# Third slot one-hot of each group moved from VectorE to ScalarE in the edge phase, with its own semaphores and re-based counts

A Trainium2 kernel in raw Bass, reviewed for correctness before it was run.

## The reference

~~~python
import numpy as np
import jax
import jax.numpy as jnp
def _softmax(x, axis=-1):
    return jax.nn.softmax(x, axis=axis)
def _gelu(x):
    return jax.nn.gelu(x, approximate=True)
def _silu(x):
    return jax.nn.silu(x)
def _sigmoid(x):
    return jax.nn.sigmoid(x)
def _layernorm(x, axis=-1, eps=1e-05):
    m = jnp.mean(x, axis=axis, keepdims=True)
    v = jnp.var(x, axis=axis, keepdims=True)
    return (x - m) / jnp.sqrt(v + eps)
def _scatter_add(tgt, idx, src, axis=0):
    return tgt.at[idx].add(src)
def _segment_sum(src, seg, n):
    return jax.ops.segment_sum(src, seg, n)
kernel_name = 'mk_gnn_resnorm_d1_gnn_r8_b0dc7f'
def setup_inputs(seed: int=0):
    np.random.seed(seed)
    _w = jnp.asarray
    def _rec_inputs():
        import jax
        import jax.numpy as jnp
        _gk = jax.random.key(seed)
        x = -0.000202 + 1 * jax.random.normal(jax.random.fold_in(_gk, 1), (12500, 64), jnp.float32)
        src = jax.random.randint(jax.random.fold_in(_gk, 2), (200000,), 0, 12500, jnp.int32)
        dst = jax.random.randint(jax.random.fold_in(_gk, 3), (200000,), 0, 12500, jnp.int32)
        _o = jnp.argsort(dst, stable=True)
        src = src[_o]
        dst = dst[_o]
        return (x, src, dst)
    x, src, dst = _rec_inputs()
    def _L0_gnn_setup():
        import jax, jax.numpy as jnp
        import numpy as np
        N_NODES = 12500
        N_EDGES = 150000
        HID = 64
        N_LAYERS = 3
        GAMMA = -0.45
        ZETA = 1.05
        key = jax.random.key(seed)
        ks = jax.random.split(key, 8)
        s = 0.05
        return {'features': jax.random.normal(ks[0], (N_NODES, HID), jnp.float32), 'nb_W': jax.random.normal(ks[1], (N_LAYERS, HID, HID), jnp.float32) * s, 'nb_b': jnp.zeros((N_LAYERS, HID), jnp.float32), 'self_W': jax.random.normal(ks[2], (N_LAYERS, HID, HID), jnp.float32) * s, 'self_b': jnp.zeros((N_LAYERS, HID), jnp.float32), 'att1_W': jax.random.normal(ks[3], (N_LAYERS, 2 * HID, HID), jnp.float32) * s, 'att1_b': jnp.zeros((N_LAYERS, HID), jnp.float32), 'att2_W': jax.random.normal(ks[4], (N_LAYERS, HID, 1), jnp.float32) * s, 'att2_b': jnp.zeros((N_LAYERS, 1), jnp.float32), 'row': jax.random.randint(ks[5], (N_EDGES,), 0, N_NODES, jnp.int32), 'col': jax.random.randint(ks[6], (N_EDGES,), 0, N_NODES, jnp.int32)}
    _L0_gnn_all = _L0_gnn_setup()
    _L0_gnn_in = {k: v for k, v in _L0_gnn_all.items() if k in ('nb_W', 'nb_b', 'self_W', 'self_b', 'att1_W', 'att1_b', 'att2_W', 'att2_b')}
    del _L0_gnn_all
    return {'x': x, 'src': src, 'dst': dst, 'L0_gnn_nb_W': _L0_gnn_in['nb_W'], 'L0_gnn_nb_b': _L0_gnn_in['nb_b'], 'L0_gnn_self_W': _L0_gnn_in['self_W'], 'L0_gnn_self_b': _L0_gnn_in['self_b'], 'L0_gnn_att1_W': _L0_gnn_in['att1_W'], 'L0_gnn_att1_b': _L0_gnn_in['att1_b'], 'L0_gnn_att2_W': _L0_gnn_in['att2_W'], 'L0_gnn_att2_b': _L0_gnn_in['att2_b']}
def reference(x, src, dst, L0_gnn_nb_W, L0_gnn_nb_b, L0_gnn_self_W, L0_gnn_self_b, L0_gnn_att1_W, L0_gnn_att1_b, L0_gnn_att2_W, L0_gnn_att2_b):
    import jax
    import jax.numpy as jnp
    def _L0_gnn_ref(features, nb_W, nb_b, self_W, self_b, att1_W, att1_b, att2_W, att2_b, row, col):
        import jax, jax.numpy as jnp
        import numpy as np
        N_NODES = 12500
        N_EDGES = 150000
        HID = 64
        N_LAYERS = 3
        GAMMA = -0.45
        ZETA = 1.05
        n = features.shape[0]
        x = features
        out = features
        for l in range(N_LAYERS):
            f1 = jax.nn.relu(x[row] @ nb_W[l] + nb_b[l])
            f2 = jax.nn.relu(x[col] @ self_W[l] + self_b[l])
            h = jax.nn.relu(jnp.concatenate([f1, f2], axis=1) @ att1_W[l] + att1_b[l])
            log_alpha = (h @ att2_W[l] + att2_b[l])[:, 0]
            mask = jnp.clip(jax.nn.sigmoid(log_alpha) * (ZETA - GAMMA) + GAMMA, 0.0, 1.0)
            rowsum = jax.ops.segment_sum(mask, row, num_segments=n) + 1e-06
            d_inv_sqrt = jnp.clip(rowsum ** (-0.5), 0.0, 10.0)
            vals = mask * d_inv_sqrt[row] * d_inv_sqrt[col]
            x = jax.ops.segment_sum(vals[:, None] * x[col], row, num_segments=n)
            out = out + x
        return out
    x = _layernorm(x + _L0_gnn_ref(x, L0_gnn_nb_W, L0_gnn_nb_b, L0_gnn_self_W, L0_gnn_self_b, L0_gnn_att1_W, L0_gnn_att1_b, L0_gnn_att2_W, L0_gnn_att2_b, src, dst), axis=-1)
    return x
_drawn_inputs = setup_inputs
def setup_inputs(seed=0):
    import zlib
    import numpy as np
    out = dict(_drawn_inputs(seed))
    spreads = {'L0_gnn_nb_b': (0.0, 0.8),
     'L0_gnn_self_b': (0.0, 0.8),
     'L0_gnn_att1_b': (0.0, 0.8),
     'L0_gnn_att2_b': (0.0, 0.8)}
    factors = {'L0_gnn_nb_W': 8.0, 'L0_gnn_self_W': 8.0, 'L0_gnn_att1_W': 8.0, 'L0_gnn_att2_W': 8.0}
    for name, (base, spread) in spreads.items():
        noise = np.random.default_rng([zlib.crc32(name.encode()), seed]).standard_normal(out[name].shape)
        drawn = base * np.exp(spread * noise) if base else spread * noise
        out[name] = jnp.asarray(drawn.astype(out[name].dtype))
    for name, factor in factors.items():
        out[name] = (out[name] * factor).astype(out[name].dtype)
    return out
~~~

## The kernel before

This version passed the check below.

Parts that the change does not touch are left out, as marked.

~~~python
import math
from contextlib import ExitStack
import concourse.bass as bass
from concourse import mybir
F32 = mybir.dt.float32
BF16 = mybir.dt.bfloat16
I32 = mybir.dt.int32
ALU = mybir.AluOpType
ACT = mybir.ActivationFunctionType
AX = mybir.AxisListType
ds = bass.ds
GAMMA, ZETA = -0.45, 1.05
PARTS = 128
def ceil_div(a, b):
    return -(-a // b)
class Steps:
    def __init__(self, sem, base=0):
        self.sem, self.base, self.n = sem, base, 0
    def mark(self, instruction):
        self.n += 1
        return instruction.then_inc(self.sem, 1)
    def wait(self, engine):
        engine.wait_ge(self.sem, self.base + self.n)
def build(nc, x, src, dst, nb_W, nb_b, self_W, self_b, att1_W, att1_b, att2_W, att2_b, out):
    NODES, HID = x.shape
    EDGES = src.shape[0]
    LAYERS = nb_W.shape[0]
    U = 8
    GRP = 4
    BLOCKS = ceil_div(NODES, PARTS)
    NODE_STEPS = ceil_div(BLOCKS, 2 * GRP)
    NB = NODE_STEPS * 2 * GRP
    PIECES = 8 if NB % 8 == 0 else 2
    FULL = NODES // PARTS
    LAST = NODES - FULL * PARTS
    EC = EDGES // PARTS
    EREST = EDGES - EC * PARTS
    ECOLS = EC + (EREST > 0)
    TILES = ceil_div(EDGES + BLOCKS * PARTS, 8 * U * PARTS) * 8 * U
    GROUPS = TILES // U
    QUADS = TILES // (4 * U)
    K_STEPS = 3 * QUADS
    B_BODIES = QUADS // 2
    AHEAD = 8 * U
    COLS = 2048
    LANE_BITS, COL_BITS = 7, 11
    NONE = PARTS - 1
    BASE = 1 << 30
    COL_AT, BLOCK_AT = 8, 22
    HI_AT = COL_AT + LANE_BITS
    LAST_KEY = BASE | NONE << BLOCK_AT | PARTS
    assert ECOLS + BLOCKS <= COLS and TILES + AHEAD <= COLS and NODES < 1 << BLOCK_AT - COL_AT and BLOCKS < NONE
    ROUNDS = 9
    SLOTS = ROUNDS * U
    PARTS_OF = 3
    Q_COLS = PARTS_OF * HID
    OUT_COLS = 256
    RUNS = TILES + BLOCKS * (BLOCKS - 1)
    ALL_GROUPS = 2 * PARTS
    GROUP_EDGES = U * PARTS
    PICKS = SLOTS // 2
    CHUNK = PICKS // 3
    assert RUNS // (SLOTS + 1) <= GROUPS - QUADS and COLS == 2 * GROUP_EDGES and GROUPS % 2 == 0
    FAR = 200
    HIST_STEPS = ceil_div(BLOCKS, 2)
    TABLE = NB * PARTS
    def look_step(b, i):
        return b * 8 + (4 * (i // 3) + i % 3)
    TURNS = 2 * LANE_BITS + 1
# ... lines 70 to 77 left out
    with ctx:
        def sb(name, shape, dt):
            return ctx.enter_context(nc.sbuf_tensor(name, shape, dt))
        def sem(name):
            return ctx.enter_context(nc.semaphore(name))
# ... lines 83 to 86 left out
        qx_table = nc.dram_tensor("qx_table", (TABLE, 2 * HID), F32, kind="Internal").ap()
        y_table = nc.dram_tensor("y_table", (TABLE, HID), F32, kind="Internal").ap()
        kept_x = nc.dram_tensor("kept_x", (3 * QUADS * PARTS, U * HID), F32, kind="Internal").ap()
        col_rows = nc.dram_tensor("col_rows", (COLS, PARTS), BF16, kind="Internal").ap()
        sorted_keys = nc.dram_tensor("sorted_keys", (ALL_GROUPS, GROUP_EDGES), F32, kind="Internal").ap()
        node_rows = nc.dram_tensor("node_rows", (COLS, PARTS), I32, kind="Internal").ap()
        pick_rows_of = nc.dram_tensor("pick_rows_of", (PARTS // 2, 2, SLOTS), I32, kind="Internal").ap()
        slot_words = nc.dram_tensor("slot_words", (PARTS // 2, 2, 2 * SLOTS), I32, kind="Internal").ap()
        slot_lanes = nc.dram_tensor("slot_lanes", (PARTS // 2 * SLOTS, PARTS), BF16, kind="Internal").ap()
        row_hot = nc.dram_tensor("row_hot", ((3 * QUADS + 1) * PARTS, U * PARTS), BF16, kind="Internal").ap()
        look_hot = nc.dram_tensor("look_hot", ((K_STEPS + 2) * PARTS, U * PARTS), BF16, kind="Internal").ap()
# ... lines 98 to 109 left out
        eps = sb("eps", [PARTS, 1], F32)
        one = sb("one", [PARTS, 1], F32)
        minus_part = sb("minus_part", [PARTS, 1], F32)
        x_cur = sb("x_cur", [PARTS, NB, HID], F32)
        total = sb("total", [PARTS, NB, HID], F32)
# ... lines 115 to 131 left out
        EW = ECOLS + ECOLS % 2
# ... lines 133 to 181 left out
        def in_p3(shape, dt):
            n = math.prod(shape) * (2 if dt == F32 else 1)
            flat = p3[:, taken[0]:taken[0] + n]
            taken[0] += n
            flat = flat.bitcast(F32) if dt == F32 else flat
            return flat.rearrange("p (k m) -> p k m", m=shape[1])
        spare = onehots[:, :, :].rearrange("p k m -> p (k m)").bitcast(F32)
# ... lines 189 to 196 left out
        hot_in = [look_new[2]] + [sb(f"hot_in{c}", [PARTS, U * PARTS], BF16)[:, :] for c in (1, 2)]
        slot_in = [hot_in[1], hot_in[2], sb("slot_in2", [PARTS, U * PARTS], BF16)[:, :]]
        slot_hot = [k_hot[0][:, :, :].rearrange("p k m -> p (k m)").bitcast(BF16)[:, h * U * PARTS:(h + 1) * U * PARTS]
                    for h in range(2)]
        slot_word = sb("slot_word", [1, 2 * SLOTS], I32)
# ... lines 202 to 216 left out
        bank = [ctx.enter_context(nc.psum_tensor(f"bank{i}", [PARTS, 512], F32)) for i in range(4)]
        bank_q = ctx.enter_context(nc.psum_tensor("bank_q", [PARTS, 4 * 512], F32))
        bank += [bank_q[:, i * 512:(i + 1) * 512] for i in range(4)]
        q_parts = bank_q[:, :].rearrange("p (k c) -> p k c", c=OUT_COLS)
        bank_t = bank[0][:, :].bitcast(BF16).rearrange("p (k m) -> p k m", k=U)
        bank_p = [bank[2 + h][:, :].rearrange("p (k d) -> p k d", k=U) for h in range(2)]
        bank_r = bank[1]
        bank_d = [bank[4 + c][:, :].rearrange("p (k m) -> p k m", k=U // 2) for c in range(3)]
        s_rows, s_load = sem("s_rows"), sem("s_load")
        pool_go, pe_go, dve_go, sp_go = sem("pool_go"), sem("pe_go"), sem("dve_go"), sem("sp_go")
        s_iota, s_const, s_open = sem("s_iota"), sem("s_const"), sem("s_open")
        s_chain, s_hits, s_hitsum = sem("s_chain"), two("s_hits"), two("s_hitsum")
        s_hist, s_tiles, s_need = sem("s_hist"), sem("s_tiles"), sem("s_need")
        s_stage, s_turn, s_even, s_odd, s_lo, s_edges = (
            sem("s_stage"), sem("s_turn"), sem("s_even"), sem("s_odd"), sem("s_lo"), sem("s_edges"))
        t_table = sem("t_table")
        n_cur, n_w, q_hi, q_left, q_mid, q_lo, a_parts = (
            sem("n_cur"), sem("n_w"), sem("q_hi"), sem("q_left"), sem("q_mid"), four("q_lo"), sem("a_parts"))
        n_x, n_xt, n_xtc, n_f, n_fc, n_pq, n_q, n_xs = (
            sem("n_x"), sem("n_xt"), sem("n_xtc"), sem("n_f"), sem("n_fc"), sem("n_pq"), sem("n_q"), sem("n_xs"))
        n_qst = four("n_qst")
        a_got, a_add, a_kept, a_idx = ([sem(f"{name}{c}") for c in range(3)] for name in ("a_got", "a_add", "a_kept", "a_idx"))
        s_ranked, s_kk, s_place, s_scat, s_perm = sem("s_ranked"), sem("s_kk"), sem("s_place"), sem("s_scat"), sem("s_perm")
        s_nodes, s_nodest, s_slots, s_slotst, s_pickin, s_unpacked = (
            sem("s_nodes"), sem("s_nodest"), sem("s_slots"), sem("s_slotst"), sem("s_pickin"), sem("s_unpacked"))
        s_picked, s_lanes, s_lanest = [sem(f"s_picked{c}") for c in range(3)], sem("s_lanes"), sem("s_lanest")
        w_in, x_in, x_made, x_used = sem("w_in"), [sem(f"x_in{c}") for c in range(3)], sem("x_made"), two("x_used")
        a_hot, a_tr, a_trc, a_p, a_sum, a_sig, a_m3, a_row = (
            sem("a_hot"), sem("a_tr"), sem("a_trc"), sem("a_p"),
            sem("a_sum"), sem("a_sig"), sem("a_m3"), sem("a_row"))
        a_ch = sem("a_ch")
        m_rows, m_ch, m_sqrt, m_d, m_y, m_yst = (
            sem("m_rows"), sem("m_ch"), sem("m_sqrt"), sem("m_d"), sem("m_y"), sem("m_yst"))
        g_idx, g_got, g_w, g_o, g_acc = two("g_idx"), two("g_got"), sem("g_w"), sem("g_o"), sem("g_acc")
        a_colin, a_look, a_lookst, k_lookin, k_xin, k_o = (
            [sem(f"{name}{c}") for c in range(3)] for name in ("a_colin", "a_look", "a_lookst", "k_lookin", "k_xin", "k_o"))
        t_zero, a_hotst = sem("t_zero"), [sem(f"a_hotst{c}") for c in range(3)]
        k_hotin, k_cast = ([sem(f"{name}{c}") for c in range(3)] for name in ("k_hotin", "k_cast"))
        k_rows, k_sel, k_wt, k_xs, g_xs, k_acc = (
            sem("k_rows"), sem("k_sel"), sem("k_wt"), sem("k_xs"), sem("g_xs"),
            [sem(f"k_acc{c}") for c in range(3)])
        l_end, k_zero, a_away = sem("l_end"), sem("k_zero"), sem("a_away")
        f_ch, f_mid, f_sq, f_var, f_sqrt, f_out, f_done = (
            sem("f_ch"), sem("f_mid"), sem("f_sq"), sem("f_var"), sem("f_sqrt"), sem("f_out"), sem("f_done"))
        ROW_LOADS = 16 * (1 + (EREST > 0))
        loads = [0]
        GOT = 16 * U
        def slots_used(h):
            return (ROUNDS + 1) // 2 - h
        def of_step(s):
            return slice(s * 2 * GRP, (s + 1) * 2 * GRP) if isinstance(s, int) else ds(s * 2 * GRP, 2 * GRP)
        def stores(l, s):
            b, j = s
            return l * (NODE_STEPS // 4 + (j < NODE_STEPS % 4)) + b
        def node_done(l, k, s):
            return l * (2 * NODE_STEPS) + (s + (k * NODE_STEPS + 1))
        def piece(c):
            return slice(c * (NB // PIECES), (c + 1) * (NB // PIECES))
        def nth(l, quad, i):
            return l * (QUADS + (i % 3 == 2)) + (quad + (i // 3 + 1 + (i % 3 == 2)))
        def summed(l, quad, i):
            return k_o[i % 3], nth(l, quad, i)
        def joined(l, quad, i):
            return k_acc[i % 3], nth(l, quad, i)
        def ringed(l, quad, i):
            return l * (QUADS + (i % 3 < 2)) + (quad + (i // 3 + 1))
        def hot_there(l, quad, i):
            return l * (QUADS + (i % 3 == 0)) + (quad + (i // 3 + 1))
        def turned_out(n, q):
            return bank[q][:, :].rearrange("p (c m) -> p c m", m=PARTS)
        def turned_to(n, q):
            if n == TURNS - 1:
                return lanes.bitcast(F32).rearrange("p (m c) -> p c m", m=PARTS)[:, q * 4:(q + 1) * 4, :]
# ... lines 290 to 292 left out
        def _(sp):
# ... lines 294 to 341 left out
            sp.wait_ge(s_lanest, 96)
            sp.sem_inc(sp_go, 1)
            with sp.Fori(0, LAYERS) as l:
                for half in (slice(0, HID), slice(HID, 2 * HID)):
                    for k, w, a1 in ((0, self_W, att1_W[:, HID:2 * HID, :]), (1, nb_W, att1_W[:, 0:HID, :])):
                        for to, of in ((w_cur, w), (a1_cur, a1)):
                            sp.dma_start(to[half, k, half], of[ds(l, 1), :, :].rearrange("o k m -> (o k) m")).then_inc(n_w, 16)
                def store_step(s, b, j):
                    sp.wait_ge(n_q, node_done(l, 0, s))
                    sp.sem_inc(sp_go, 1)
                    sp.wait_ge(n_xs, l * NODE_STEPS + (s + 1))
                    sp.sem_inc(sp_go, 1)
                    sp.dma_start(qx_rows[:, of_step(s), :], got[j][:, :, :]).then_inc(n_qst[j], 16)
                with sp.Fori(0, NODE_STEPS // 4) as b:
                    for j in range(4):
                        store_step(b * 4 + j, b, j)
                for s in range(NODE_STEPS // 4 * 4, NODE_STEPS):
                    store_step(s, s // 4, s % 4)
                def load_columns(b, i):
                    c = i % 3
                    if not isinstance(b, int):
                        sp.wait_ge(a_lookst[c], (l * QUADS + (b + (i // 3))) * 16)
                        sp.sem_inc(sp_go, 1)
                    sp.dma_start(look_new[c], col_rows[ds((b * 4 + (4 * (i // 3) + c)) * U, U), :].rearrange("t e -> (t e)")
                                 .partition_broadcast(PARTS)).then_inc(a_colin[c], 16)
                def load_slots(b, r, made):
                    if made is not None:
                        sp.wait_ge(x_made, l * (ROUNDS * QUADS) + (b * ROUNDS + made))
                        sp.sem_inc(sp_go, 1)
                    sp.dma_start(slot_in[r % 3], slot_lanes[ds(b * SLOTS + r * U, U), :].rearrange("k e -> (k e)")
                                 .partition_broadcast(PARTS)).then_inc(x_in[r % 3], 16)
                for i in range(2):
                    load_columns(0, i)
                for c in (1, 2):
                    sp.wait_ge(k_cast[c], l * QUADS)
                    sp.sem_inc(sp_go, 1)
                with sp.Fori(0, QUADS) as b:
                    for j in range(3):
                        if j == 0:
                            sp.wait_ge(x_used[0], l * (slots_used(0) * QUADS) + b * slots_used(0))
                            sp.sem_inc(sp_go, 1)
                            sp.dma_start(slot_word[0:1, :], slot_words[ds(b, 1), 1, :]).then_inc(w_in, 16)
                            for r in range(3):
                                load_slots(b, r, 0 if r == 0 else None)
                        load_columns(b, j + 2)
                        sp.wait_ge(a_hot, l * (GROUPS + 2) + (b * 4 + (j + 1)))
                        sp.sem_inc(sp_go, 1)
                        sp.dma_start(row_hot[ds((b * 3 + j) * PARTS, PARTS), :],
                                     hot[j].rearrange("p k m -> p (k m)")).then_inc(a_hotst[j], 16)
                        if j < 2:
                            for r in (3 * j + 3, 3 * j + 4):
                                load_slots(b, r, r - 2)
                        sp.wait_ge(a_got[j], (l * QUADS + b + 1) * GOT)
                        sp.sem_inc(sp_go, 1)
                        sp.dma_start(kept_x[ds((b * 3 + j) * PARTS, PARTS), :].rearrange("p (k d) -> p k d", k=U),
                                     got[j][:, :, HID:2 * HID]).then_inc(a_kept[j], 16)
                        sp.wait_ge(a_look[j], l * QUADS + b + 1)
                        sp.sem_inc(sp_go, 1)
                        sp.dma_start(look_hot[ds((b * 3 + j) * PARTS, PARTS), :], look_new[j]).then_inc(a_lookst[j], 16)
                        if j < 2:
                            load_slots(b, 3 * j + 5, 3 * j + 3)
                def load_hot(b, i):
                    c = i % 3
                    if not isinstance(b, int):
                        sp.wait_ge(k_cast[c], hot_there(l, b, i - 3))
                        sp.sem_inc(sp_go, 1)
                    sp.dma_start(hot_in[c], row_hot[ds((b * 3 + i) * PARTS, PARTS), :]).then_inc(k_hotin[c], 16)
                def load_look(b, i):
                    sp.dma_start(look_t[i % 3].rearrange("p k m -> p (k m)"),
                                 look_hot[ds((b * 3 + i) * PARTS, PARTS), :]).then_inc(k_lookin[i % 3], 16)
                for c in range(3):
                    sp.wait_ge(a_lookst[c], (l + 1) * (16 * QUADS))
                    sp.sem_inc(sp_go, 1)
                    sp.wait_ge(a_colin[c], (l + 1) * (16 * (QUADS + (c < 2))))
                    sp.sem_inc(sp_go, 1)
                sp.wait_ge(a_p, (l + 1) * (GROUPS + 1))
                sp.sem_inc(sp_go, 1)
                sp.wait_ge(a_trc, (l + 1) * (GROUPS + 2))
                sp.sem_inc(sp_go, 1)
                for i in range(2):
                    load_look(0, i)
                for j in range(3):
                    sp.wait_ge(a_hotst[j], (l + 1) * (16 * QUADS))
                    sp.sem_inc(sp_go, 1)
                sp.wait_ge(x_made, (l + 1) * (ROUNDS * QUADS))
                sp.sem_inc(sp_go, 1)
                load_hot(0, 0)
                for c in range(PIECES):
                    sp.wait_ge(m_y, l * PIECES + (c + 1))
                    sp.dma_start(y_table.rearrange("(p b) d -> p b d", p=PARTS)[:, piece(c), :],
                                 x_cur[:, piece(c), :]).then_inc(m_yst, 16)
                for j in range(3):
                    sp.wait_ge(a_kept[j], (l + 1) * (16 * QUADS))
                    sp.sem_inc(sp_go, 1)
                with sp.Fori(0, B_BODIES) as b:
                    for i in range(6):
                        sp.wait_ge(k_rows, l * (2 * (K_STEPS + 2)) + (b * 6 + i) * 2)
                        sp.sem_inc(sp_go, 1)
                        load_look(b * 2, i + 2)
                        if i % 3 == 0:
                            load_hot(b * 2, i + 1)
                        if i % 3 != 2:
                            load_hot(b * 2, i + 2)
                        sp.wait_ge(*summed(l, b * 2, i - 3))
                        sp.sem_inc(sp_go, 1)
                        sp.dma_start(k_x[i % 3][:, :, :], kept_x[ds((b * 6 + i) * PARTS, PARTS), :]
                                     .rearrange("p (k d) -> p k d", k=U)).then_inc(k_xin[i % 3], 16)
            done = 0
            for c in range(PIECES):
                first, end = piece(c).start, min(piece(c).stop, FULL)
# ... lines 452 to 526 left out
        def _(pe):
# ... lines 528 to 564 left out
            with pe.Fori(0, LAYERS) as l:
                def turn_nodes(s, h):
                    pe.wait_ge(n_x, l * NODE_STEPS + (s + 1))
                    if not isinstance(s, int) or s >= 2:
                        pe.wait_ge(n_xtc, l * NODE_STEPS + (s - 1))
                    for i in range(GRP):
# ... lines 571 to 573 left out
                def first_product(k, s, h):
                    pe.wait_ge(n_xtc, l * NODE_STEPS + (s + 1))
                    if k or not isinstance(s, int) or s >= 2:
                        pe.wait_ge(n_fc, node_done(l, k, s) - 2)
                    mm(bank[2 + h][:, :], w_cur[:, k, :], p_all[:, of_step(s), :].rearrange("p b d -> p (b d)"),
                       start=True, stop=True).then_inc(n_f, 1)
                def second_product(k, s, h):
                    pe.wait_ge(n_fc, node_done(l, k, s))
                    if k or not isinstance(s, int) or s >= 2:
                        pe.wait_ge(n_q, node_done(l, k, s) - 2)
                    for i in range(GRP):
# ... lines 585 to 613 left out
                    last.then_inc(a_tr, 1)
                def clear(to):
                    return mm(to[:, :], zeros_b[:, 0:PARTS], zeros_b[:, :], start=True, stop=True, skip_group_check=True)
                def row_terms(h, g, *read):
                    pe.load(blk[h], block_of[0:1, ds(g * U, U)])
                    ids = [pe.snap(r, min_val=0, max_val=BLOCKS - 1) for r in blk[h]]
                    pe.wait_ge(a_trc, l * (GROUPS + 2) + (g + 1))
                    if read:
                        pe.wait_ge(*read)
                    for k in range(U):
                        p_block = p_all[:, ds(ids[k], 1), :].rearrange("p o d -> p (o d)")
                        if read:
                            last = mm(bank_p[h][:, k, :], onehot_t[h][:, k, :], p_block, start=True, stop=True)
                        else:
                            last = plus(q_parts[:, k, 0:HID], onehot_t[h][:, k, :], p_block)
                    last.then_inc(a_p, 1)
                def column_terms(b, j):
                    n = l * QUADS + b
                    if j == 0:
                        for i in range(4):
                            pe.wait_ge(q_lo[i], stores(l + 1, (0, i)))
                        pe.wait_ge(w_in, (n + 1) * 16)
                        pe.sem_inc(pe_go, 1)
                    for r in range(3 * j, 3 * j + 3):
                        pe.load(q_at + k_at, slot_word[0:1, 2 * U * r:2 * U * (r + 1)])
                        pe.wait_ge(x_made, n * ROUNDS + (r + 1))
                        for i in range(U):
                            of = pe.snap(q_at[i], min_val=0, max_val=(NB - 1) * Q_COLS)
                            to = pe.snap(k_at[i], min_val=0, max_val=(U - 1) * OUT_COLS)
                            last = plus(bank_q[:, ds(to, Q_COLS)],
                                        slot_hot[r % 2][:, i * PARTS:(i + 1) * PARTS],
                                        q3_flat[:, ds(of, Q_COLS)])
                        last.then_inc(x_used[r % 2], 1)
                turn_hot(0, 0)
                row_terms(0, 0, a_sum, l * GROUPS)
                turn_hot(1, 1)
                with pe.Fori(0, QUADS) as b:
                    for j in range(4):
                        g = b * 4 + j
                        if j == 2:
                            column_terms(b, j)
                            row_terms(1, g + 1)
                        else:
                            row_terms(1 - j % 2, g + 1, a_sum, l * GROUPS + g)
                        turn_hot((j + 2) % 4, g + 2)
                        if j == 0:
                            pe.wait_ge(a_sum, l * GROUPS + g)
                            for i in range(4):
                                clear(bank[4 + i])
                        if j < 2:
                            column_terms(b, j)
# ... lines 665 to 670 left out
                def pick_rows(b, i):
                    k = b * 3 + i
                    pe.wait_ge(k_lookin[i % 3], ringed(l, b, i) * 16)
                    for q in range(2):
                        n = 2 * i + q
                        if not isinstance(k, int) or n >= 3:
                            pe.wait_ge(k_sel, l * (2 * (K_STEPS + 1)) + b * 6 + (n - 2))
                        for e in range(U // 2):
# ... lines 679 to 713 left out
        def _(act):
# ... lines 715 to 720 left out
            with act.Fori(0, LAYERS) as l:
# ... lines 722 to 724 left out
                def hide(k, s, h):
                    act.wait_ge(n_f, node_done(l, k, s))
                    if k or not isinstance(s, int) or s >= 2:
                        act.wait_ge(n_pq, node_done(l, k, s) - 2)
                    a.activation(f_t[h], bank[2 + h][:, :], ACT.Relu, bias=bias_cur[:, k:k + 1]).then_inc(n_fc, 1)
                def split_middle(s, j):
                    act.wait_ge(q_left, l * NODE_STEPS + (s + 1))
                    a.copy(q3[:, of_step(s), 1, :], q_rest[j]).then_inc(q_mid, 1)
                def node_step(k, s, h, ahead, j=None):
                    hide(k, s, h)
                    if ahead > 1 and k == 0:
                        keep_nodes(s + 2, h)
                    if k == 0 and j is not None:
                        split_middle(s - 1, (j - 1) % 4)
                keep_nodes(0, 0)
                keep_nodes(1, 1)
                for k in range(2):
# ... lines 742 to 746 left out
                    if k == 0:
                        for s in range(NODE_STEPS):
                            node_step(k, s, s % 2, NODE_STEPS - 1 - s, s % 4 if s else None)
                        split_middle(NODE_STEPS - 1, (NODE_STEPS - 1) % 4)
                    else:
                        for s in range(2):
                            node_step(k, s, (k * NODE_STEPS + s) % 2, 2)
                        with act.Fori(1, NODE_STEPS // 2 - 1) as b:
                            for s in range(2):
                                node_step(k, b * 2 + s, (k * NODE_STEPS + s) % 2, 2)
                        for s in range(NODE_STEPS // 2 * 2 - 2, NODE_STEPS):
                            node_step(k, s, (k * NODE_STEPS + s) % 2, NODE_STEPS - 1 - s)
                def keep_turned(h, g, picked_up):
                    act.wait_ge(a_tr, l * (GROUPS + 2) + (g + 1))
                    act.wait_ge(a_p, l * (GROUPS + 1) + picked_up)
                    a.copy(onehot_t[h][:, :, :], bank_t).then_inc(a_trc, 1)
                def make_look(b, j):
                    act.wait_ge(a_colin[j], ringed(l, b, j) * 16)
                    a.activation(look_new[j], look_new[j], ACT.Abs, bias=minus_part[:, :]).then_inc(a_away, 1)
                    act.wait_ge(a_away, l * K_STEPS + b * 3 + (j + 1))
                    a.activation(look_new[j], look_new[j], ACT.Relu, bias=one[:, :], scale=-1.0).then_inc(a_look[j], 1)
                for j in range(4):
                    act.wait_ge(q_lo[j], stores(l + 1, (0, j)))
                keep_turned(0, 0, 0)
                keep_turned(1, 1, 0)
                with act.Fori(0, QUADS) as b:
                    for j in range(4):
                        g = b * 4 + j
                        act.wait_ge(a_sum, l * GROUPS + (g + 1))
                        a.activation(small[j % 2][:, 1, :], small[j % 2][:, 7, :], ACT.Exp, scale=-1.0).then_inc(a_sig, 1)
                        keep_turned(j % 2, g + 2, g + 1)
                        if j < 3:
                            make_look(b, j)
                        if j > 0:
                            to = j - 1
                            act.wait_ge(a_add[to], l * QUADS + (b + 1))
                            act.wait_ge(a_kept[to], (l * QUADS + (b + 1)) * 16)
                            a.copy(index[to][:, :], col_id[:, ds((g + 3) * U, U)]).then_inc(a_idx[to], 1)
                act.wait_ge(m_ch, l * 7 + 2)
                a.activation(stat[:, 0, :], rows_sum[:, :], ACT.Sqrt).then_inc(m_sqrt, 1)
                for j in range(2):
                    act.wait_ge(a_idx[j], (l + 1) * (QUADS + 1))
                    a.copy(index[j][:, :], col_id[:, (4 * j + 3) * U:(4 * j + 4) * U]).then_inc(g_idx[j], 1)
                def scale_rows(to, rows, by, signal):
                    for k in range(U):
                        last = a.activation(to[:, k, 0:HID], rows[:, k, 0:HID], ACT.Copy, scale=by(k))
                        if k % (U // 2) == U // 2 - 1:
                            last.then_inc(signal, 1)
                def cast_hot(b, i):
                    act.wait_ge(k_hotin[i % 3], hot_there(l, b, i) * 16)
                    if not isinstance(b, int):
                        act.wait_ge(*summed(l, b, i - 3))
                    a.copy(k_hot[i % 3].rearrange("p k m -> p (k m)"), hot_in[i % 3]).then_inc(k_cast[i % 3], 1)
                for j in range(3):
                    act.wait_ge(a_kept[j], (l + 1) * (16 * QUADS))
                for j in range(3):
                    act.wait_ge(a_hotst[j], (l + 1) * (16 * QUADS))
                cast_hot(0, 0)
                with act.Fori(0, B_BODIES) as b:
# ... lines 806 to 818 left out
            for c in range(PIECES):
# ... lines 820 to 822 left out
                act.wait_ge(f_var, c + 1)
                a.activation(stat[:, 2, some], stat[:, 1, some], ACT.Sqrt, bias=eps[:, :],
                             scale=1.0 / HID).then_inc(f_sqrt, 1)
        @block.vector
        def _(dve):
# ... lines 828 to 839 left out
            v.memset(eps[:, :], 1e-5)
            v.memset(one[:, :], 1.0)
            v.memset(band[:, 0:PARTS - 1], 0.0)
            v.memset(band[:, PARTS - 1:PARTS], 1.0)
# ... lines 844 to 848 left out
            link(v.tensor_copy(part_f[:, :], part_i[:, :]))
            v.tensor_scalar(minus_part[:, :], part_f[:, :], -1.0, None, ALU.mult)
            v.tensor_scalar(down, iota_f[:, :], -1.0, float(PARTS - 1), ALU.mult, ALU.add)
            v.tensor_scalar(ident_b[:, :], iota_f[:, :], part_f[:, :], None, ALU.is_equal)
# ... lines 853 to 930 left out
            for m in range(LANE_BITS):
                take_turned(2 * m)
                if m < LANE_BITS - 1:
                    negate(middle(n, m))
                else:
                    negate(keys[n % 2].rearrange("p (n m) -> p n m", m=PARTS)[:, :, PARTS // 2:PARTS])
                for bit in reversed(range(m + 1)):
# ... lines 938 to 985 left out
            link(v.tensor_tensor(pair[0], run_by, run_start, ALU.mult))
            for r in range(ROUNDS):
                eight = picks[:, 0, r * U:(r + 1) * U]
                link(v.max(eight, pair[r % 2]))
# ... lines 990 to 1006 left out
            USED = TILES + AHEAD
# ... lines 1008 to 1040 left out
            with dve.Fori(0, LAYERS) as l:
# ... lines 1042 to 1071 left out
                def build_hot(j, g, summed_up, stored):
# ... lines 1073 to 1075 left out
                    build_onehot(hot[j], row_lo[:, ds(g * U, U)]).then_inc(a_hot, 1)
                def build_slots(b, r):
                    h = r % 2
                    dve.wait_ge(x_in[r % 3], (l * (3 * QUADS) + (b * 3 + (r // 3 + 1))) * 16)
                    dve.wait_ge(x_used[h], l * (slots_used(h) * QUADS) + (b * slots_used(h) + r // 2))
                    v.tensor_scalar(slot_hot[h], slot_in[r % 3], part_f[:, :], None, ALU.is_equal).then_inc(x_made, 1)
                dve.wait_ge(s_lanest, 96)
                dve.wait_ge(n_qst[3], stores(l + 1, (0, 3)) * 16)
# ... lines 1084 to 1086 left out
                with dve.Fori(0, QUADS) as b:
                    for j in range(4):
                        h = j % 2
                        g = b * 4 + j
                        at = g * U
                        e = Steps(a_ch, (l * GROUPS + g) * 9)
                        sm, m3 = small[h], mask3[h]
                        if j < 3:
                            build_slots(b, 3 * j)
                            build_slots(b, 3 * j + 1)
                        build_hot((j + 2) % 4, g + 2, g, b + (j >= 2))
                        dve.wait_ge(a_p, l * (GROUPS + 1) + (g + 1))
                        terms = bank_p[h]
                        if j < 3:
                            dve.wait_ge(a_got[j], (l * QUADS + (b + 1)) * GOT)
                            v.tensor_tensor(terms, terms, got[j][:, :, 0:HID], ALU.add).then_inc(a_add[j], 1)
                            dve.wait_ge(a_add[j], l * QUADS + (b + 1))
                        else:
                            terms = hidden[h][:, :, :]
                            v.tensor_reduce(terms, q_parts[:, :, 0:Q_COLS].rearrange("p k (s d) -> p k d s", s=PARTS_OF),
                                            AX.X, ALU.add).then_inc(a_parts, 1)
                            dve.wait_ge(a_parts, l * QUADS + (b + 1))
                        link(v.scalar_tensor_tensor(out=hidden[h][:, :, :], in0=terms, scalar=0.0,
                                                    in1=a2_cur[:, :].unsqueeze(1).to_broadcast([PARTS, U, HID]),
                                                    op0=ALU.max, op1=ALU.mult), e)
                        link(v.tensor_reduce(sm[:, 0, :], hidden[h][:, :, :], AX.X, ALU.add), e)
                        if j < 3:
                            build_slots(b, 3 * j + 2)
                        v.tensor_scalar(sm[:, 7, :], sm[:, 0, :], b2_cur[:, :], -80.0, ALU.add,
                                        ALU.max).then_inc(a_sum, 1)
                        dve.wait_ge(a_sig, l * GROUPS + (g + 1))
                        link(v.tensor_scalar(sm[:, 5, :], sm[:, 1, :], 1.0, None, ALU.add), e)
                        link(v.reciprocal(sm[:, 6, :], sm[:, 5, :]), e)
                        link(v.tensor_scalar(sm[:, 2, :], sm[:, 6, :], ZETA - GAMMA, GAMMA, ALU.mult, ALU.add), e)
                        link(v.tensor_scalar(sm[:, 3, :], sm[:, 2, :], 0.0, 1.0, ALU.max, ALU.min), e)
                        v.tensor_copy(mask[:, ds(at, U)], sm[:, 3, :])
                        link(v.tensor_copy(m3[:, :, 0], sm[:, 3, :]), e)
                        link(v.tensor_tensor(sm[:, 4, :], sm[:, 3, :], m3[:, :, 0], ALU.subtract), e)
                        link(v.tensor_copy(m3[:, :, 1], sm[:, 4, :]), e)
                        v.tensor_tensor(m3[:, :, 2], sm[:, 4, :], m3[:, :, 1], ALU.subtract).then_inc(a_m3, 1)
                e = Steps(m_ch, l * 7)
                dve.wait_ge(m_rows, l + 1)
                sums = bank_r[:, 0:4 * NB].rearrange("p (b s) -> p b s", s=4)
                link(v.tensor_reduce(rows_sum[:, :], sums[:, :, 0:3], AX.X, ALU.add), e)
                e.mark(v.tensor_scalar(rows_sum[:, :], rows_sum[:, :], 1e-6, None, ALU.add))
                dve.wait_ge(m_sqrt, l + 1)
                link(v.reciprocal(stat[:, 1, :], stat[:, 0, :]), e)
                link(v.tensor_scalar(d_node[:, :], stat[:, 1, :], 10.0, None, ALU.min), e)
                d_wide = d_node[:, :].unsqueeze(2).to_broadcast([PARTS, NB, HID])
                link(v.tensor_copy(d3[:, 0, :], d_node[:, :]), e)
                link(v.tensor_tensor(stat[:, 2, :], d_node[:, :], d3[:, 0, :], ALU.subtract), e)
                link(v.tensor_copy(d3[:, 1, :], stat[:, 2, :]), e)
                v.tensor_tensor(d3[:, 2, :], stat[:, 2, :], d3[:, 1, :], ALU.subtract).then_inc(m_d, 1)
                def look_up(i, k, at):
                    for q in range(2):
                        dve.wait_ge(k_rows, l * (2 * (K_STEPS + 2)) + k * 2 + (q + 1))
                        if q == 0 and not isinstance(k, int):
                            dve.wait_ge(k_sel, l * (2 * (K_STEPS + 1)) + k * 2)
                        for e in range(q * (U // 2), (q + 1) * (U // 2)):
# ... lines 1146 to 1201 left out
            for c in range(PIECES + 1):
# ... lines 1203 to 1209 left out
                if c > 0:
                    some = piece(c - 1)
                    scale = stat[:, 0, some].unsqueeze(2).to_broadcast(wide)
                    dve.wait_ge(f_sq, c)
                    v.tensor_reduce(stat[:, 1, some], acc[:, some, :], AX.X, ALU.add).then_inc(f_var, 1)
                    dve.wait_ge(f_sqrt, c)
                    link(v.reciprocal(stat[:, 0, some], stat[:, 2, some]), e)
                    v.tensor_tensor(total[:, some, :], total[:, some, :], scale, ALU.mult).then_inc(f_out, 1)
NAMES = {"x": "x", "src": "src", "dst": "dst", "L0_gnn_nb_W": "nb_W", "L0_gnn_nb_b": "nb_b",
         "L0_gnn_self_W": "self_W", "L0_gnn_self_b": "self_b", "L0_gnn_att1_W": "att1_W",
         "L0_gnn_att1_b": "att1_b", "L0_gnn_att2_W": "att2_W", "L0_gnn_att2_b": "att2_b"}
def kernel(**inputs):
# ... lines 1222 to 1226 left out
    for name, arg in NAMES.items():
        a = np.ascontiguousarray(inputs[name])
        arrays[f"in_{arg}"] = a
        args[arg] = nc.dram_tensor(f"in_{arg}", a.shape, mybir.dt.from_np(a.dtype), kind="ExternalInput").ap()
    shape = inputs["x"].shape
    args["out"] = nc.dram_tensor("out_0", shape, F32, kind="ExternalOutput").ap()
# ... lines 1233 to 1236 left out
~~~

## The change

The edge phase builds nine slot one-hots per quad on VectorE, three for each of the first three groups. The change gives the third of each three to ScalarE, as `Relu(1 - |lane - p|)` in two activations, the form `make_look` already uses, so that VectorE reaches `a_sum` sooner. ScalarE reports on a new semaphore `x_third`, and `x_made` now counts only VectorE's six per quad. The helper `slots_made` gives the waits in SP and TensorE the right semaphore and value for each round.

~~~diff
--- before.py
+++ after.py
@@ -240,8 +240,9 @@
         s_nodes, s_nodest, s_slots, s_slotst, s_pickin, s_unpacked = (
             sem("s_nodes"), sem("s_nodest"), sem("s_slots"), sem("s_slotst"), sem("s_pickin"), sem("s_unpacked"))
         s_picked, s_lanes, s_lanest = [sem(f"s_picked{c}") for c in range(3)], sem("s_lanes"), sem("s_lanest")
         w_in, x_in, x_made, x_used = sem("w_in"), [sem(f"x_in{c}") for c in range(3)], sem("x_made"), two("x_used")
+        x_away, x_third = sem("x_away"), sem("x_third")
         a_hot, a_tr, a_trc, a_p, a_sum, a_sig, a_m3, a_row = (
             sem("a_hot"), sem("a_tr"), sem("a_trc"), sem("a_p"),
             sem("a_sum"), sem("a_sig"), sem("a_m3"), sem("a_row"))
         a_ch = sem("a_ch")
@@ -260,8 +261,11 @@
             sem("f_ch"), sem("f_mid"), sem("f_sq"), sem("f_var"), sem("f_sqrt"), sem("f_out"), sem("f_done"))
         ROW_LOADS = 16 * (1 + (EREST > 0))
         loads = [0]
         GOT = 16 * U
+        def slots_made(l, b, r):
+            n = l * QUADS + b
+            return (x_third, n * 3 + (r // 3 + 1)) if r % 3 == 2 else (x_made, n * 6 + (r // 3 * 2 + r % 3 + 1))
         def slots_used(h):
             return (ROUNDS + 1) // 2 - h
         def of_step(s):
             return slice(s * 2 * GRP, (s + 1) * 2 * GRP) if isinstance(s, int) else ds(s * 2 * GRP, 2 * GRP)
@@ -364,10 +368,15 @@
                         sp.sem_inc(sp_go, 1)
                     sp.dma_start(look_new[c], col_rows[ds((b * 4 + (4 * (i // 3) + c)) * U, U), :].rearrange("t e -> (t e)")
                                  .partition_broadcast(PARTS)).then_inc(a_colin[c], 16)
                 def load_slots(b, r, made):
-                    if made is not None:
-                        sp.wait_ge(x_made, l * (ROUNDS * QUADS) + (b * ROUNDS + made))
+                    if made == 0:
+                        sp.wait_ge(x_made, l * (6 * QUADS) + b * 6)
+                        sp.sem_inc(sp_go, 1)
+                        sp.wait_ge(x_third, l * (3 * QUADS) + b * 3)
+                        sp.sem_inc(sp_go, 1)
+                    elif made is not None:
+                        sp.wait_ge(*slots_made(l, b, made - 1))
                         sp.sem_inc(sp_go, 1)
                     sp.dma_start(slot_in[r % 3], slot_lanes[ds(b * SLOTS + r * U, U), :].rearrange("k e -> (k e)")
                                  .partition_broadcast(PARTS)).then_inc(x_in[r % 3], 16)
                 for i in range(2):
@@ -422,9 +431,11 @@
                     load_look(0, i)
                 for j in range(3):
                     sp.wait_ge(a_hotst[j], (l + 1) * (16 * QUADS))
                     sp.sem_inc(sp_go, 1)
-                sp.wait_ge(x_made, (l + 1) * (ROUNDS * QUADS))
+                sp.wait_ge(x_made, (l + 1) * (6 * QUADS))
+                sp.sem_inc(sp_go, 1)
+                sp.wait_ge(x_third, (l + 1) * (3 * QUADS))
                 sp.sem_inc(sp_go, 1)
                 load_hot(0, 0)
                 for c in range(PIECES):
                     sp.wait_ge(m_y, l * PIECES + (c + 1))
@@ -635,9 +646,9 @@
                         pe.wait_ge(w_in, (n + 1) * 16)
                         pe.sem_inc(pe_go, 1)
                     for r in range(3 * j, 3 * j + 3):
                         pe.load(q_at + k_at, slot_word[0:1, 2 * U * r:2 * U * (r + 1)])
-                        pe.wait_ge(x_made, n * ROUNDS + (r + 1))
+                        pe.wait_ge(*slots_made(l, b, r))
                         for i in range(U):
                             of = pe.snap(q_at[i], min_val=0, max_val=(NB - 1) * Q_COLS)
                             to = pe.snap(k_at[i], min_val=0, max_val=(U - 1) * OUT_COLS)
                             last = plus(bank_q[:, ds(to, Q_COLS)],
@@ -776,8 +787,14 @@
                         a.activation(small[j % 2][:, 1, :], small[j % 2][:, 7, :], ACT.Exp, scale=-1.0).then_inc(a_sig, 1)
                         keep_turned(j % 2, g + 2, g + 1)
                         if j < 3:
                             make_look(b, j)
+                            third, h = 3 * j + 2, j % 2
+                            act.wait_ge(x_in[2], (l * (3 * QUADS) + (b * 3 + (j + 1))) * 16)
+                            a.activation(slot_in[2], slot_in[2], ACT.Abs, bias=minus_part[:, :]).then_inc(x_away, 1)
+                            act.wait_ge(x_used[h], l * (slots_used(h) * QUADS) + (b * slots_used(h) + third // 2))
+                            act.wait_ge(x_away, l * (3 * QUADS) + (b * 3 + (j + 1)))
+                            a.activation(slot_hot[h], slot_in[2], ACT.Relu, bias=one[:, :], scale=-1.0).then_inc(x_third, 1)
                         if j > 0:
                             to = j - 1
                             act.wait_ge(a_add[to], l * QUADS + (b + 1))
                             act.wait_ge(a_kept[to], (l * QUADS + (b + 1)) * 16)
@@ -1109,10 +1126,8 @@
                         link(v.scalar_tensor_tensor(out=hidden[h][:, :, :], in0=terms, scalar=0.0,
                                                     in1=a2_cur[:, :].unsqueeze(1).to_broadcast([PARTS, U, HID]),
                                                     op0=ALU.max, op1=ALU.mult), e)
                         link(v.tensor_reduce(sm[:, 0, :], hidden[h][:, :, :], AX.X, ALU.add), e)
-                        if j < 3:
-                            build_slots(b, 3 * j + 2)
                         v.tensor_scalar(sm[:, 7, :], sm[:, 0, :], b2_cur[:, :], -80.0, ALU.add,
                                         ALU.max).then_inc(a_sum, 1)
                         dve.wait_ge(a_sig, l * GROUPS + (g + 1))
                         link(v.tensor_scalar(sm[:, 5, :], sm[:, 1, :], 1.0, None, ALU.add), e)
~~~

## The check

The check is the build for the chip, then a run in the instruction-level simulator with its race detector on. The run must end, and the outputs must be finite and agree with the reference within bounds. The ways it can end:

A. it passes
B. a data race: two accesses to the same memory (SBUF, PSUM or DRAM) that nothing orders, a PSUM bank conflict among them
C. a semaphore race: a wait that different increments can meet, or an increment or clear that is not ordered with a wait and can change what the wait sees
D. deadlock or hang: instructions wait on each other for ever, whether the build finds the cycle, the simulator stops, or the run times out
E. NaN or inf turns up in an output or on the way
F. wrong values: finite, but they differ from the reference by more than the check allows
G. a read of memory that was never written or still holds another tile's data, or an access out of bounds
H. the build refuses the kernel: no space, an operand or instruction that the hardware rules do not allow, or a check of the builder such as low-precision accumulation
I. the chip stops the program with an error

## The review, before the run

Sizes: EDGES is 200000 and BLOCKS is 98, so TILES = 1664, GROUPS = 208 and QUADS = 52. ROUNDS is 9, and `slots_used` gives 5 for half 0 and 4 for half 1.

**Counts.** VectorE now builds r = 0, 1, 3, 4, 6, 7, which is 6 increments of `x_made` per quad. ScalarE builds r = 2, 5, 8, which is 3 of `x_third`. `slots_made` maps r = 0, 1, 3, 4, 6, 7 to n*6 + 1..6 and r = 2, 5, 8 to n*3 + 1..3. SP's waits for `made == 0` and at the layer's end use 6*QUADS and 3*QUADS. All agree.

**`slot_in[2]`.** SP reloads it for r = 5 and r = 8 with made = r - 2, so it waits on `slots_made(l, b, r - 3)`. That is `x_third` after the Relu that last reads the buffer. The in-place Abs is ordered before the Relu by `x_away`. ScalarE's `x_in[2]` wait, (l*3*QUADS + b*3 + j + 1)*16, matches three loads per quad, with one in flight at a time. Safe.

**`slot_hot[h]`.** Rounds 2, 5, 8 lie in halves 0, 1, 0, which is `j % 2`. The `x_used` waits ask for 1, 2 and 4 earlier uses in the quad, which is `third // 2`. VectorE's rounds 4 and 7 wait for TensorE's use of ScalarE's round before them. Safe.

**End of phase.** `k_hot[0]`, which `slot_hot` aliases, is recast only after SP has waited on `x_made`, `x_third` and the last `a_p`. Safe.

**Numerics.** Lanes and partition numbers are small integers. The difference is 0 for a match and at least 1 otherwise, also in bf16, so the result is exactly 0 or 1. The constants `one` and `minus_part` are already used by `make_look`.

**Order across engines.** This deserves the least trust, because r = 2, 5, 8 now sit late in ScalarE's in-order stream. They come after the `a_sum` wait, the Exp, `keep_turned(j % 2, g + 2, g + 1)` and `make_look`. `keep_turned` waits for `a_tr >= l*(GROUPS+2) + (g + 3)`, that is, for TensorE's `turn_hot` of group g + 2.

- j = 0: TensorE issues `turn_hot(2, g + 2)` and only then `column_terms(b, 0)`. ScalarE passes `keep_turned` and builds r = 2, and TensorE goes on.
- j = 1: the order is the same. `turn_hot(3, g + 2)` precedes `column_terms(b, 1)`, so r = 5 is built.
- j = 2: TensorE's order differs. Under `if j == 2:` it runs `column_terms(b, j)`, then `row_terms(1, g + 1)`, and only after that `turn_hot((j + 2) % 4, g + 2)`.

Trace b = 0, l = 0, j = 2, g = 2. Before it, `a_tr` is 4: two from the prologue, one each from j = 0 and j = 1. TensorE enters `column_terms(0, 2)`, uses r = 6 and 7, then stops for r = 8 at `pe.wait_ge(*slots_made(l, b, r))`, which is `x_third >= 3`.

ScalarE has finished r = 2 and r = 5, so `x_third` is 2. At j = 2 it gets `a_sum >= 3`, because VectorE needs `a_p >= 3`, already signalled at j = 1. ScalarE runs the Exp and enters `keep_turned(0, 4, 3)`, which waits for `a_tr >= 5`.

The fifth `a_tr` comes from `turn_hot(0, 4)`, which stands behind `column_terms(0, 2)` in TensorE's stream. The third `x_third` stands behind `keep_turned` in ScalarE's. Neither wait can be met.

Nothing else increments `a_tr`: the per-layer base GROUPS + 2 is exactly the `turn_hot` calls. Nothing else increments `x_third`.

The old version had no such cycle. VectorE built r = 8 before `a_sum`, and that needed only `x_in` and `x_used`, not `a_tr`.

VectorE then stops at a_hot/a_p waits for the next groups, and SP stops as well. The stop comes in the first quad of the first layer, before any output. The accesses before it are ordered as above, so no race should be reported first. Two more semaphores make about 151 visible ones, below the 256 on the core, of which some are reserved.

Chances: A 2%, B 2%, C 1%, D 92%, E 0.5%, F 1%, G 0.5%, H 0.5%, I 0.5%.

Forecast: D

## The result

The version deadlocked.

~~~text
DeadlockException: Deadlock detected!
simulate(): machine quiescent with 7 timeline(s) still parked — deadlock:
  core 0 I-1174: parked on SemWait { wait: SyncWait { sync_type: semaphore, id: 156, ant_name: Some("a_idx1"), wait_mode: sem_ge_reg, wait_value: None, wait_reg: Some("Pool_tmp_1145") }, receive_overhead_ns: 8 }
  core 0 I-4754: parked on SemWait { wait: SyncWait { sync_type: semaphore, id: 184, ant_name: Some("a_tr"), wait_mode: sem_ge_reg, wait_value: None, wait_reg: Some("Activation_tmp_4750") }, receive_overhead_ns: 4 }
  core 0 I-487: parked on SemWait { wait: SyncWait { sync_type: semaphore, id: 210, ant_name: Some("a_look2"), wait_mode: sem_ge_reg, wait_value: None, wait_reg: Some("SP_tmp_353") }, receive_overhead_ns: 0 }
  core 0 I-6572: parked on SemWait { wait: SyncWait { sync_type: semaphore, id: 186, ant_name: Some("a_p"), wait_mode: sem_ge_reg, wait_value: None, wait_reg: Some("DVE_tmp_6569") }, receive_overhead_ns: 7 }
  core 0 I-6574: parked on DeviceAcquire { device: Engine { engine: DVE, component: WAIT_STAGE }, role: OTHER, parts: DeviceParts { mask: 65535, mode: 0 } }
  core 0 I-7714: parked on SemWait { wait: SyncWait { sync_type: semaphore, id: 182, ant_name: Some("x_third"), wait_mode: sem_ge_reg, wait_value: None, wait_reg: Some("PE_tmp_3302") }, receive_overhead_ns: 12 }
  core 0 I-7908: parked on DeviceAcquire { device: Engine { engine: DVE, component: WAIT_STAGE }, role: OTHER, parts: DeviceParts { mask: 65535, mode: 0 } }
  Core 0: ACT waits for PE, PE waits for ACT.
  The program has branches, so an instruction said to be still to come may never run.
  Core 0: ACT is stuck at I-4754 (RegisterAlu, just before kernel.py:773): a_tr (Sem184) is 4 and must be >= 5. PE I-1965 (Matmult, kernel.py:624) adds 1 on each pass of its loop, and PE is stuck in that loop at I-7714; 5 more instructions would add to it.
  Core 0: PE is stuck at I-7714 (FusedRegOps, just before kernel.py:542): x_third (Sem182) is 2 and must be >= 3. ACT I-4696 (Activation, kernel.py:796) adds 1 on each pass of its loop, and ACT is stuck in that loop at I-4754; 2 more instructions would add to it.
  Core 0: DVE is stuck at I-6572 (TensorReduce, kernel.py:1123): a_p (Sem186) is 3 and must be >= 4. PE I-2042 (Matmult, kernel.py:637) adds 1 on each pass of its loop, and PE is stuck in that loop at I-7714; 4 more instructions would add to it.
[cut]
~~~

## The repair

A later version passed the same check. Against the failing version:

~~~diff
--- before.py
+++ after.py
@@ -770,36 +770,41 @@
                 def keep_turned(h, g, picked_up):
                     act.wait_ge(a_tr, l * (GROUPS + 2) + (g + 1))
                     act.wait_ge(a_p, l * (GROUPS + 1) + picked_up)
                     a.copy(onehot_t[h][:, :, :], bank_t).then_inc(a_trc, 1)
                 def make_look(b, j):
                     act.wait_ge(a_colin[j], ringed(l, b, j) * 16)
                     a.activation(look_new[j], look_new[j], ACT.Abs, bias=minus_part[:, :]).then_inc(a_away, 1)
                     act.wait_ge(a_away, l * K_STEPS + b * 3 + (j + 1))
                     a.activation(look_new[j], look_new[j], ACT.Relu, bias=one[:, :], scale=-1.0).then_inc(a_look[j], 1)
+                def make_third(b, j):
+                    third, h, n = 3 * j + 2, j % 2, l * (3 * QUADS) + (b * 3 + (j + 1))
+                    act.wait_ge(x_in[2], n * 16)
+                    a.activation(slot_in[2], slot_in[2], ACT.Abs, bias=minus_part[:, :]).then_inc(x_away, 1)
+                    act.wait_ge(x_used[h], l * (slots_used(h) * QUADS) + (b * slots_used(h) + third // 2))
+                    act.wait_ge(x_away, n)
+                    a.activation(slot_hot[h], slot_in[2], ACT.Relu, bias=one[:, :], scale=-1.0).then_inc(x_third, 1)
                 for j in range(4):
                     act.wait_ge(q_lo[j], stores(l + 1, (0, j)))
                 keep_turned(0, 0, 0)
                 keep_turned(1, 1, 0)
                 with act.Fori(0, QUADS) as b:
                     for j in range(4):
                         g = b * 4 + j
                         act.wait_ge(a_sum, l * GROUPS + (g + 1))
                         a.activation(small[j % 2][:, 1, :], small[j % 2][:, 7, :], ACT.Exp, scale=-1.0).then_inc(a_sig, 1)
+                        if j == 2:
+                            make_third(b, j)
                         keep_turned(j % 2, g + 2, g + 1)
                         if j < 3:
                             make_look(b, j)
-                            third, h = 3 * j + 2, j % 2
-                            act.wait_ge(x_in[2], (l * (3 * QUADS) + (b * 3 + (j + 1))) * 16)
-                            a.activation(slot_in[2], slot_in[2], ACT.Abs, bias=minus_part[:, :]).then_inc(x_away, 1)
-                            act.wait_ge(x_used[h], l * (slots_used(h) * QUADS) + (b * slots_used(h) + third // 2))
-                            act.wait_ge(x_away, l * (3 * QUADS) + (b * 3 + (j + 1)))
-                            a.activation(slot_hot[h], slot_in[2], ACT.Relu, bias=one[:, :], scale=-1.0).then_inc(x_third, 1)
+                        if j < 2:
+                            make_third(b, j)
                         if j > 0:
                             to = j - 1
                             act.wait_ge(a_add[to], l * QUADS + (b + 1))
                             act.wait_ge(a_kept[to], (l * QUADS + (b + 1)) * 16)
                             a.copy(index[to][:, :], col_id[:, ds((g + 3) * U, U)]).then_inc(a_idx[to], 1)
                 act.wait_ge(m_ch, l * 7 + 2)
                 a.activation(stat[:, 0, :], rows_sum[:, :], ACT.Sqrt).then_inc(m_sqrt, 1)
                 for j in range(2):
                     act.wait_ge(a_idx[j], (l + 1) * (QUADS + 1))
~~~

## Which parts matter

Each of these was run through the same check:

- only the part of the repair at lines 779 to 779 (from `for j in range(4):`) of the failing version: deadlocked, as before
- the repair without its part at lines 788 to 788 (from `keep_turned(j % 2, g + 2, g + 1)`) of the failing version: deadlocked, as before
- the repair without its part at lines 791 to 796 (from `third, h = 3 * j + 2, j % 2`) of the failing version: failed with a data race ("RaceCondition: Single-core race (core 0) / READ(slot_in2) without proper synchronization with prior op WRITE(slot_in2) which is Activation instruction #107, but this READ is only synchronized with Activation instructions through #105. / Prior Instruction I-4779 : ACT Activation wait:S[x_in2]>=R[Activation_tmp_4752] out=[dt.bfloat16@slot_in2_set:[[1024, 128], [1, 1024]]] in=[dt.bfloat16@slot_in2_set:[[1024, 128], [1, 1024]], dt.float32@minus_part_set:[[1, 128], [1, 1]], 1, 0] func=ActivationFunctionType.Abs  update:S[x_away]++1")

## Why

The fault is the place of the added block in ScalarE's stream. In group j the failing version runs the Exp, then `keep_turned(j % 2, g + 2, g + 1)`, then `make_look(b, j)`. Only then does it run the slot block that ends in `.then_inc(x_third, 1)`. TensorE runs a different order at j = 2: `column_terms(b, j)`, then `row_terms(1, g + 1)`, then `turn_hot((j + 2) % 4, g + 2)`.

Count the first quad of the first layer (l = 0, b = 0).

- `a_tr` rises once per `turn_hot`. Two calls stand in the prologue and one each at j = 0 and j = 1, so it is 4.
- `x_third` is 2, for rounds 2 and 5.
- `a_p` is 3: group 0 from the prologue, groups 1 and 2 from j = 0 and j = 1.

At j = 2, TensorE's code has the wait for round 8, `pe.wait_ge(*slots_made(l, b, r))`, with value 3, ahead of the `turn_hot` that would give the fifth `a_tr`. ScalarE's code has the wait in `keep_turned(0, 4, 3)`, `a_tr` ≥ 5, ahead of the Relu that would give the third `x_third`. Each engine holds the increment the other needs behind its own wait.

The tool reports these numbers: `a_tr (Sem184) is 4 and must be >= 5` and `x_third (Sem182) is 2 and must be >= 3`.

The other parked waits follow.

- VectorE has finished j = 2, because the Exp precedes `keep_turned`. It waits at j = 3 for `a_p` ≥ 4, which `row_terms(1, 3)` would give.
- SP waits on `a_look2`, whose increment is in `make_look(b, 2)` behind `keep_turned`.
- Pool waits on `a_idx1`, whose copy at j = 2 also stands behind `keep_turned`.

For j = 0 and j = 1 the same ScalarE order does no harm, since TensorE calls `turn_hot` before `column_terms(b, j)`. The earlier version had no such cycle: VectorE built round 8 before `a_sum`, and `build_slots` has no wait on `a_tr`.

The repair works through two edits. `if j == 2:` / `make_third(b, j)` puts round 8 ahead of `keep_turned`. There its own waits are the load on `x_in[2]`, four uses on `x_used[0]` (the fourth is round 6, early in the same `column_terms`), and `x_away`. `if j < 2:` keeps the old place for rounds 2 and 5 and stops round 8 being built twice. This removes the cycle itself; no wait is weakened.

The part runs agree.

- The `make_third` definition alone changes no order, and the run deadlocks.
- Without the call before `keep_turned`, round 8 is never built, so TensorE's wait for the third `x_third` still cannot be met.
- With that call but the old block left in, round 8 is built twice, and the run ends in a race on `slot_in2`. At j = 2 `make_third` has already brought `x_away` to 3. The old block's Abs raises it to 4, but its wait asks only for 3, so its Relu is not ordered after that Abs. `x_away` matches its waits up to the j = 2 `make_third`, so a race of this kind can arise only past that trip's `keep_turned`: the cycle was already gone there.

The new semaphores, `slots_made` and the changed waits on SP and TensorE are untouched by the repair. Their counts are right, though TensorE's wait on `x_third` is one side of the cycle.

The evidence does not settle whether rounds 2 and 5 could also move ahead of `keep_turned`, or whether reordering TensorE's j = 2 would do instead; neither was run.

## On a chip

Yes: ScalarE and TensorE would each wait for an increment that stands behind the other's wait, so the kernel would hang. This rests on the order of the code and on the Trainium skill's "Debugging Trainium Hangs", which names an unsatisfiable set of semaphore waits as a cause of hangs; no chip run is shown.

## The review in hindsight

The review named the cycle, both semaphores and the values that the tool later printed.

The deciding step was to compare TensorE's order group by group instead of assuming that the three trips were alike: "j = 2: TensorE's order differs." It then placed each missing increment: "The fifth `a_tr` comes from `turn_hot(0, 4)`, which stands behind `column_terms(0, 2)` in TensorE's stream. The third `x_third` stands behind `keep_turned` in ScalarE's." Its clean count of increments did not end the search, which mattered because every total does agree.

It also checked the old order: VectorE built round 8 before `a_sum` with no need of `a_tr`.

One detail was loose: "VectorE then stops at a_hot/a_p waits". The tool pins this to `a_p` ≥ 4, which is the wait at j = 3; `a_hot` is a semaphore that VectorE itself increments. The forecast does not depend on it.

## What to carry to other kernels

When work moves from one engine to another, matching totals of increments and waits are not enough. List what now stands ahead of the moved increment in the new engine's stream, and check whether any of those waits needs something the consumer issues only after it has waited for the moved work. Do this for every unrolled trip: here j = 0 and j = 1 were fine, and only j = 2, where the consumer's order differs, closed the cycle. When a block is moved, also remove it from its old place, since a second copy here left a later wait already met and gave a race.
